# A change to a kernel

A Trainium2 kernel in Tile. Each change is traced through the code before it is run; then its result is given, and at the end why.

## The inputs

The reference program's inputs, by name, type and shape:

~~~text
x: float32 [1, 4096, 512]
ctx_1024: float32 [1, 3202, 512]
itok_BxS2_4_31999: int32 [1, 3202]
ctxb_2048x64: float32 [1, 3202, 64]
L0_xattn_A: float32 [64, 64]
L0_xattn_Bmat: float32 [512, 64]
L0_xattn_Cmat: float32 [64, 512]
L0_xattn_W_in: float32 [512, 512]
L0_xattn_b_in: float32 [512]
L0_xattn_W_qkv: float32 [1536, 512]
L0_xattn_b_qkv: float32 [1536]
L0_xattn_W_o: float32 [512, 512]
L0_xattn_b_o: float32 [512]
L0_xattn_W_prog: float32 [512, 64]
L0_xattn_b_prog: float32 [512]
L0_xattn_g1: float32 [512]
L0_xattn_beta1: float32 [512]
L0_xattn_g2: float32 [512]
L0_xattn_beta2: float32 [512]
~~~

## The kernel

This version passes the check below. Parts that the changes do not touch are left out, as marked.

~~~python
from contextlib import ExitStack
import concourse.bass as bass
import concourse.tile as tile
from concourse import mybir
from concourse.masks import make_identity
from concourse._compat import with_exitstack
F32 = mybir.dt.float32
BF16 = mybir.dt.bfloat16
I32 = mybir.dt.int32
AF = mybir.ActivationFunctionType
ALU = mybir.AluOpType
AX = mybir.AxisListType
PSUM = bass.MemoryType.PSUM
DRAM = bass.MemoryType.DRAM
T, S2, H, NH, HD, NS = 4096, 3202, 512, 8, 64, 64
P = 128
NC = H // P
NCH = 26
CK = 124
NDC = NCH // 2
GC = 4
QB = 512
NQB = T // QB
NT = QB // P
QU = QB // 2
LAG = 3
EPS = 1e-5
L = 16
WARM = 8
NCK = T // L // 2
TOL = 2.0**-21
def keys(c):
    return CK if c < GC else CK - 1
def key0(c):
    return c * (CK - 1) + min(c, GC)
# ... lines 36 to 58 left out
):
    nc = tc.nc
    dram = ctx.enter_context(tc.tile_pool(name="dram", bufs=1, space=DRAM))
    x1d = dram.tile([T, H], F32, name="x1d")
    kd = dram.tile([NC, NDC, P, 2 * CK], F32, name="kd")
    vd = dram.tile([NC, NDC, CK, 2, P], F32, name="vd")
    const = ctx.enter_context(tc.tile_pool(name="const", bufs=1))
    u = const.tile([P, L, NCK], F32, name="u")
    ident = const.tile([P, P], F32, name="ident")
    make_identity(nc, ident)
    ones = const.tile([P, HD], F32, name="ones")
    nc.vector.memset(ones, 1.0)
    neg_half = const.tile([P, 1], F32, name="neg_half")
    nc.gpsimd.memset(neg_half, -0.5)
    g1s = const.tile([P, NC], F32, name="g1s")
    be1s = const.tile([P, NC], F32, name="be1s")
    g2s = const.tile([P, NC], F32, name="g2s")
    be2s = const.tile([P, NC], F32, name="be2s")
    bqkv = const.tile([P, 3 * NC], F32, name="bqkv")
    wc = const.tile([P, NC, NS], F32, name="wc")
    bu = const.tile([P, 1], F32, name="bu")
    rowb = const.tile([P, H], F32, name="rowb")
    modb = const.tile([P, H], F32, name="modb")
    a_t = const.tile([P, P], F32, name="a_t")
    nc.vector.memset(a_t, 0.0)
    actx = ctx.enter_context(ExitStack())
    kv = actx.enter_context(tc.tile_pool(name="kv", bufs=1))
    wq = kv.tile([P, NC, H], F32, name="wq")
    wo = kv.tile([P, NC, H], F32, name="wo")
    ln = actx.enter_context(tc.tile_pool(name="ln", bufs=2))
    def normalize(xt, n, name, later=False, pool=None):
        pool = pool or ln
        st = pool.tile([P, nc.vector.BN_STATS_DIM], F32, tag="st", name=f"st_{name}")
        nc.vector.bn_stats(st[:n], xt[:n])
        mv = pool.tile([P, nc.vector.BN_AGGR_DIM], F32, tag="mv", name=f"mv_{name}")
        nc.vector.bn_aggr(mv[:n], st[:n])
        ve = pool.tile([P, 1], F32, tag="ve", name=f"ve_{name}")
        nc.gpsimd.tensor_scalar(ve[:n], mv[:n, 1:2], EPS, None, ALU.add)
        rstd = pool.tile([P, 1], F32, tag="rstd", name=f"rstd_{name}")
        nc.gpsimd.tensor_tensor(rstd[:n], ve[:n], neg_half[:n], ALU.pow)
        nmr = pool.tile([P, 1], F32, tag="nmr", name=f"nmr_{name}")
        nc.gpsimd.tensor_scalar(
            nmr[:n], mv[:n, 0:1], rstd[:n], -1.0, ALU.mult, ALU.mult
        )
        def scaled():
            xh = pool.tile([P, H], F32, tag="xh", name=f"xh_{name}")
            nc.scalar.activation(
                xh[:n], xt[:n], AF.Identity, bias=nmr[:n], scale=rstd[:n]
            )
            return xh
        return scaled if later else scaled()
    def transposes(pool, tag, xh, n, name):
        tp = pool.tile([P, NC, P], F32, tag=tag, name=f"tp_{name}")
        for c in range(NC):
            nc.tensor.transpose(
                tp[:, c, :n], xh[:n, c * P : (c + 1) * P], ident[:n, :n]
            )
        return tp[:, :, :n]
    xp_ = actx.enter_context(tc.tile_pool(name="xp", bufs=2))
    xnp = actx.enter_context(tc.tile_pool(name="xnp", bufs=2))
    qp = actx.enter_context(tc.tile_pool(name="qp", bufs=6))
    ps_m = actx.enter_context(tc.tile_pool(name="ps_m", bufs=2, space=PSUM))
    qt = {}
    def queries(Q, fetched=None):
        xns = []
        for half in range(2):
            xn = xnp.tile([P, NC, QU], F32, tag="xn", name=f"xn_{Q}_{half}")
            xns.append(xn)
            for t in range(NT // 2):
                r = Q * QB + half * QU + t * P
                if fetched:
                    xt = fetched[:, half * (NT // 2) + t, :]
                else:
                    xt = xp_.tile([P, H], F32, tag="x", name=f"x_{r}", bufs=3)
                    nc.sync.dma_start(xt, x[r : r + P, :])
                    yield False
                scaled = normalize(xt, P, f"x{r}", later=True)
                yield False
                yield False
                xh = scaled()
                yield False
                tp = transposes(ps_m, "m", xh, P, f"x{r}")
                yield True
                nc.scalar.copy(xn[:, :, t * P : (t + 1) * P], tp)
                yield False
                yield False
        for hp in range(NC):
            pq = ps_m.tile([P, 512], F32, tag="m", name=f"pq_{Q}_{hp}")
            for half in range(2):
                for i in range(NC):
                    nc.tensor.matmul(
                        pq[:, half * QU : (half + 1) * QU],
                        wq[:, i, hp * P : (hp + 1) * P],
                        xns[half][:, i, :],
                        start=(i == 0),
                        stop=(i == NC - 1),
                    )
            yield True
            t = qp.tile([P, QB], F32, tag="q", name=f"q_{Q}_{hp}")
            nc.scalar.activation(
                t, pq, AF.Identity, bias=bias[:, hp : hp + 1], scale=HD**-0.5
            )
            qt[Q, hp] = t
            yield False
    prep = ExitStack()
    kps = prep.enter_context(tc.tile_pool(name="kps", bufs=2, space=PSUM))
    wp = prep.enter_context(tc.tile_pool(name="wkv", bufs=1))
    cin = prep.enter_context(tc.tile_pool(name="cin", bufs=3))
    ctp = prep.enter_context(tc.tile_pool(name="cT", bufs=2))
    wsrc = wqkv_t.rearrange("(c p) o -> p c o", p=P)
    bias = const.tile([P, 3 * NC], F32, name="bias")
    wk = wp.tile([P, NC, H], F32, name="wk")
    wv = wp.tile([P, NC, H], F32, name="wv")
    raw = [wp.tile([P, NC, H], F32, name=f"raw_{k}") for k in "qkv"]
    def fetch_w(k, queue, part=slice(0, NC)):
        queue.dma_start(raw[k][:, part], wsrc[:, part, k * H : (k + 1) * H])
    def gain(k, w):
        for i in range(NC):
            nc.vector.tensor_scalar(
                w[:, i, :], raw[k][:, i, :], g1s[:, i : i + 1], None, ALU.mult
            )
    def shift(k):
        pr = ps_m.tile([P, 512], F32, tag="m", name=f"pr_{k}")
        for i in range(NC):
            nc.tensor.matmul(
                pr[0:1, :], be1s[:, i : i + 1], raw[k][:, i, :],
                start=(i == 0), stop=(i == NC - 1),
            )
        yield
        row = wp.tile([1, H], F32, name=f"shift_{k}")
        nc.vector.tensor_copy(row, pr[0:1, :])
        yield
        pb = ps_m.tile([P, 512], F32, tag="m", name=f"pb_{k}")
        for o in range(NC):
            nc.tensor.matmul(
                pb[:, o : o + 1], row[:, o * P : (o + 1) * P], ones[0:1, 0:1],
                start=True, stop=True,
            )
        yield
        nc.vector.tensor_tensor(
            bias[:, k * NC : (k + 1) * NC],
            pb[:, :NC],
            bqkv[:, k * NC : (k + 1) * NC],
            ALU.add,
        )
        yield
    def side():
        fetch_w(0, nc.scalar)
        yield from shift(2)
        win = wp.tile([P, NC, H], F32, name="win")
        nc.scalar.dma_start(win, w_in.rearrange("(c p) i -> p c i", p=P))
        bm = wp.tile([P, NC, NS], F32, name="bm")
        nc.scalar.dma_start(bm, bmat.rearrange("(c p) s -> p c s", p=P))
        bi = wp.tile([P, NC], F32, name="bi")
# ... lines 213 to 215 left out
        cb = wp.tile([P, S2 // P, NS], F32, name="cb")
        a = S2 // P * P
        nc.scalar.dma_start(cb, ctxb[:a, :].rearrange("(p c) d -> p c d", p=P))
        cb2 = wp.tile([S2 - a, NS], F32, name="cb2")
        nc.scalar.dma_start(cb2, ctxb[a:, :])
        x0 = wp.tile([P, NT, H], F32, name="x0")
# ... lines 222 to 225 left out
        wp_t = wp.tile([NS, H], F32, name="wp_t")
        nc.scalar.dma_start(wp_t, wprog_t)
        for k in (0, NS):
            nc.scalar.dma_start(a_t[k : k + NS, k : k + NS], at)
        yield
        nc.scalar.dma_start(wo, wo_t.rearrange("(c p) o -> p c o", p=P))
        pw = ps_m.tile([P, 512], F32, tag="m", name="pw")
        for c in range(NC):
            nc.tensor.matmul(
                pw[:NS, :], bm[:, c, :], win[:, c, :], start=(c == 0), stop=(c == NC - 1)
            )
        yield
        wct = wp.tile([NS, H], F32, name="wct")
        nc.vector.tensor_copy(wct, pw[:NS, :])
        yield
        pt = ps_m.tile([P, NC, P], F32, tag="m", name="pt")
        for i in range(NC):
            nc.tensor.transpose(
                pt[:, i, :NS], wct[:, i * P : (i + 1) * P], ident[:NS, :NS]
            )
        yield
        wcr = wp.tile([P, NC, NS], F32, name="wcr")
        nc.vector.tensor_copy(wcr, pt[:, :, :NS])
        for i in range(NC):
            nc.vector.tensor_scalar(
                wc[:, i, :], wcr[:, i, :], g2s[:, i : i + 1], None, ALU.mult
            )
        yield
        pb = ps_m.tile([P, 512], F32, tag="m", name="pb")
        for c in range(NC):
            nc.tensor.matmul(
                pb[:NS, 0:1], bm[:, c, :], bi[:, c : c + 1], start=(c == 0), stop=False
            )
        for i in range(NC):
# ... lines 260 to 265 left out
        sums = wp.tile([P, NS], F32, name="sums")
        nc.vector.tensor_reduce(sums, cb.rearrange("p c d -> p d c"), AX.X, ALU.add)
        nc.scalar.dma_start(x0, x[:QB, :].rearrange("(t p) h -> p t h", p=P))
        yield
        pm = ps_m.tile([P, 512], F32, tag="m", name="pm")
        for i, t in enumerate((sums, cb2)):
            n = t.shape[0]
            nc.tensor.matmul(
                pm[:NS, 0:1], t, ones[:n, 0:1], start=(i == 0), stop=(i == 1)
            )
        yield
        mean = wp.tile([NS, 1], F32, name="mean")
        nc.vector.tensor_scalar(mean, pm[:NS, 0:1], 1.0 / S2, None, ALU.mult)
        yield
        for dst, terms in (
            (modb, [(mean, wp_t)]),
            (rowb, [(bias[:, 2 * NC + c : 2 * NC + c + 1], wo[:, c, :]) for c in range(NC)]),
        ):
            pr = ps_m.tile([P, 512], F32, tag="m", name="pr")
            for i, (left, right) in enumerate(terms):
                nc.tensor.matmul(
                    pr, left.to_broadcast([left.shape[0], P]), right,
                    start=(i == 0), stop=(i == len(terms) - 1),
                )
# ... lines 290 to 294 left out
    def load_chunk(c):
        if c < NCH:
            n = keys(c)
            xt = cin.tile([CK, H], F32, tag="cx", name=f"cx_{c}", bufs=8)
            nc.sync.dma_start(xt[:n], ctx_in[key0(c) : key0(c) + n, :])
            cxs[c] = xt
    def norm_chunk(c):
        if c < NCH:
            xhs[c] = normalize(cxs.pop(c), keys(c), f"c{c}", pool=cin)
    def turn_chunk(c):
        if c < NCH:
            g, n = c // GC, keys(c)
            if c % GC == 0:
                cts[g] = ctp.tile([P, NC, GC * CK], F32, tag="ct", name=f"ct_{g}")
            o = key0(c) - key0(g * GC)
            copy = nc.vector.tensor_copy if c % 2 else nc.scalar.copy
            copy(cts[g][:, :, o : o + n], transposes(kps, "t", xhs.pop(c), n, f"c{c}"))
    with tc.manual_schedule():
# ... lines 313 to 331 left out
        first = shift(1)
        for c in range(NCH):
# ... lines 334 to 337 left out
            pv = kps.tile([P, 512], F32, tag="v", name=f"pv_{c}")
# ... lines 339 to 347 left out
            vs = cin.tile([CK, NC, P], F32, tag="vs", name=f"vs_{c}")
# ... lines 349 to 362 left out
            for hp in range(NC):
                pk = kps.tile([P, 512], F32, tag="k", name=f"pk_{g}_{hp}")
# ... lines 365 to 372 left out
                ks = cin.tile([P, GC * CK], F32, tag="ks", name=f"ks_{g}_{hp}")
# ... lines 374 to 385 left out
    ps_s = lctx.enter_context(tc.tile_pool(name="ps_s", bufs=2, space=PSUM))
    ps_b = lctx.enter_context(tc.tile_pool(name="ps_b", bufs=1, space=PSUM))
    ps_o = lctx.enter_context(tc.tile_pool(name="ps_o", bufs=1, space=PSUM))
    accp = actx.enter_context(tc.tile_pool(name="accp", bufs=2))
    op = actx.enter_context(tc.tile_pool(name="op", bufs=6))
    small = actx.enter_context(tc.tile_pool(name="small", bufs=2))
    kp = lctx.enter_context(tc.tile_pool(name="kp", bufs=NDC))
    sp_ = lctx.enter_context(tc.tile_pool(name="sp_", bufs=NDC + LAG + 4))
    o_t = {}
    def scores(w, c):
        n, q = keys(2 * c), w["q"]
        s = ps_s.tile([P, 2, 2, QU], F32, tag="s", name=f"s_{w['name']}_{c}")
        for b in range(2):
            for a in range(2):
                r = slice(a * HD, (a + 1) * HD)
                nc.tensor.matmul(
                    s[:n, a, b, :],
                    kts[(*w["at"][:2], c)][r, b * n : (b + 1) * n],
                    q[r],
                    start=True,
                    stop=True,
                )
        t = sp_.tile([CK, 2, 2, QU], F32, tag="s", name=f"p_{w['name']}_{c}")
        w["s"][c] = t
        w["ps"] = s
        nc.scalar.copy(t[:n], s[:n])
    def running(w, c):
        n, s = keys(2 * c), w["ps"]
        if c == 0:
            w["top"] = w["s"][0]
            return
        before = w["top"]
        if c == 1:
            w["top"] = accp.tile([CK, 2, 2, QU], F32, tag="top", name=f"top_{w['name']}")
        nc.vector.tensor_tensor(w["top"][:n], s[:n], before[:n], ALU.max)
    def maximum(w):
        m = small.tile([P, 2, 2], F32, tag="m", name=f"m_{w['name']}")
        tps = []
        for t in range(2):
            tp = ps_m.tile([P, 2, 2, CK], F32, tag="m", name=f"tt_{w['name']}_{t}")
            tps.append(tp)
            for a in range(2):
                for b in range(2):
                    nc.tensor.transpose(
                        tp[:, a, b, :],
                        w["top"][:, a, b, t * P : (t + 1) * P],
                        ident[:CK, :CK],
                    )
        yield
        for t in range(2):
            nc.vector.tensor_reduce(
                m[:, t, :], tps[t].rearrange("p a b k -> p a (b k)"), AX.X, ALU.max
            )
        yield
        mb = ps_b.tile([P, 2, QU], F32, tag="b", name=f"mb_{w['name']}")
        w["mb"] = mb
        for t in range(2):
            for a in range(2):
                nc.tensor.transpose(
                    mb[:CK, a, t * P : (t + 1) * P],
                    m[:, t, a : a + 1].to_broadcast([P, CK]),
                    ident,
                )
    def subtract(w, c):
        n, t = keys(2 * c), w["s"][c]
        nc.vector.tensor_tensor(
            t[:n],
            t[:n],
            w["mb"][:n].unsqueeze(2).to_broadcast([n, 2, 2, QU]),
            ALU.subtract,
        )
    def weights(w, c):
        n, t = keys(2 * c), w["s"][c]
        nc.scalar.activation(t[:n], t[:n], AF.Exp)
        if w["last"] and c in PE_SUMS:
            return
        before = w.get("acc")
        if before is None:
            w["acc"] = t
            return
        if c == 1:
            w["acc"] = accp.tile([CK, 2, 2, QU], F32, tag="acc", name=f"acc_{w['name']}")
        nc.gpsimd.tensor_tensor(w["acc"][:n], t[:n], before[:n], ALU.add)
    def product(w, c):
        n, t = keys(2 * c), w["s"].pop(c)
        if c == 0:
            w["po"] = ps_o.tile([P, 2, QU], F32, tag="o", name=f"po_{w['name']}")
        for b in range(2):
            for a in range(2):
                nc.tensor.matmul(
                    w["po"][a * HD : (a + 1) * HD, 0, :],
                    vts[(*w["at"][:2], c)][:n, b, a * HD : (a + 1) * HD],
                    t[:n, a, b, :],
                    start=(c == 0 and b == 0),
                    stop=(c == NDC - 1 and b == 1),
                )
        if w["last"] and c in PE_SUMS:
            if c == PE_SUMS[0]:
                w["pd"] = ps_m.tile([P, 512], F32, tag="m", name=f"pd_{w['name']}")
            sums(w["pd"], t, n, c == PE_SUMS[0], False)
    def sums(pd, t, n, start, stop):
        for b in range(2):
            for a in range(2):
                nc.tensor.matmul(
                    pd[a * HD : (a + 1) * HD, :QU],
                    ones[:n],
                    t[:n, a, b, :],
                    start=(start and b == 0),
                    stop=(stop and b == 1),
                )
    def finish_last(w):
        Q, hp, half = w["at"]
        o = o_t[Q, hp][:, half * QU : (half + 1) * QU]
        nc.scalar.copy(o, w["po"][:, 0, :])
        sums(w["pd"], w["acc"], CK, False, True)
        rd = op.tile([P, QU], F32, tag="rd", name="rd_last", bufs=1)
        for t in range(2):
            nc.vector.reciprocal(
                rd[:, t * P : (t + 1) * P], w["pd"][:, t * P : (t + 1) * P]
            )
        nc.vector.tensor_tensor(o, o, rd, ALU.mult)
    def finish(w):
        Q, hp, half = w["at"]
        name = w["name"]
        if half == 0:
            o_t[Q, hp] = op.tile([P, QB], F32, tag="o", name=f"o_{Q}_{hp}")
        o = o_t[Q, hp][:, half * QU : (half + 1) * QU]
        nc.scalar.copy(o, w["po"][:, 0, :])
        acc = w["acc"]
        both = accp.tile([CK, 2, QU], F32, tag="both", name=f"both_{name}", bufs=1)
        nc.gpsimd.tensor_tensor(both, acc[:, :, 0, :], acc[:, :, 1, :], ALU.add)
        yield False
        yield False
        pd = ps_m.tile([P, 2, 2, CK], F32, tag="m", name=f"pd_{name}")
        for t in range(2):
            for a in range(2):
                nc.tensor.transpose(
                    pd[:, t, a, :], both[:, a, t * P : (t + 1) * P], ident[:CK, :CK]
                )
        yield True
        rd = small.tile([P, 2, 2], F32, tag="rd", name=f"rd_{name}")
        nc.vector.tensor_reduce(rd, pd, AX.X, ALU.add)
        nc.vector.reciprocal(rd, rd)
        wide = op.tile([P, 2, 2, HD], F32, tag="rd", name=f"wide_{name}", bufs=1)
        nc.scalar.copy(wide, rd.unsqueeze(3).to_broadcast([P, 2, 2, HD]))
        yield False
        yield False
        rb = ps_m.tile([P, 512], F32, tag="m", name=f"rb_{name}")
        for t in range(2):
            nc.tensor.transpose(
                rb[:, t * P : (t + 1) * P],
                wide[:, t].rearrange("p a d -> p (a d)"),
                ident,
            )
        yield True
        nc.vector.tensor_tensor(o, o, rb[:, :QU], ALU.mult)
        yield False
    def project(Q, tiles=range(NT), pools=None):
        xp, n_x, n_t = pools or (xp_, 3, 1)
        for t in tiles:
            r = Q * QB + t * P
            xt = xp.tile([P, H], F32, tag="x", name=f"xr_{r}", bufs=n_x)
            nc.sync.dma_start(xt, x[r : r + P, :])
            yield False
            nc.gpsimd.tensor_tensor(xt, xt, rowb, ALU.add)
            pa = ps_m.tile([P, H], F32, tag="m", name=f"pa_{r}")
            for c in range(NC):
                nc.tensor.matmul(
                    pa,
                    o_t[Q, c][:, t * P : (t + 1) * P],
                    wo[:, c, :],
                    start=(c == 0),
                    stop=(c == NC - 1),
                )
            yield True
            x1 = xp.tile([P, H], F32, tag="x1", name=f"x1_{r}")
            nc.vector.tensor_tensor(x1, pa, xt, ALU.add)
            scaled = normalize(x1, P, f"y{r}", later=True)
            xs = x1
            if Q == NQB - 1:
                nc.gpsimd.tensor_tensor(xt, x1, modb, ALU.add)
                xs = xt
            yield False
            yield False
            yield False
            xh = scaled()
            yield False
            nc.sync.dma_start(x1d[r : r + P, :], xs)
            tp = transposes(ps_m, "m", xh, P, f"y{r}")
            yield True
            xn = xp.tile([P, NC, P], F32, tag="xn2", name=f"xn2_{r}", bufs=n_t)
            nc.scalar.copy(xn, tp)
            yield False
            yield False
            half, c0 = divmod(r // L, NCK)
            hs = slice(half * NS, (half + 1) * NS)
            pu = ps_m.tile([P, P], F32, tag="m", name=f"pu_{r}")
            for c in range(NC):
                nc.tensor.matmul(
                    pu[hs], wc[:, c, :], xn[:, c, :], start=(c == 0), stop=(c == NC - 1)
                )
            yield True
            nc.vector.tensor_scalar(
                u[hs, :, c0 : c0 + P // L].rearrange("s j c -> s c j"),
                pu[hs].rearrange("s (c j) -> s c j", j=L),
                bu[hs],
                None,
                ALU.add,
            )
            yield False
    kts, vts = {}, {}
    def load_k(i, c):
        Q, hp, half = units[i]
        if half == 0:
            t = kp.tile([P, 2 * CK], F32, tag="k", name=f"k_{Q}_{hp}_{c}")
            n = 2 * keys(2 * c)
            nc.sync.dma_start(t[:, :n], kd[hp, c, :, :n])
            kts[Q, hp, c] = t
    def load_v(i, c):
        Q, hp, half = units[i]
        if half == 0:
            t = kp.tile([CK, 2, P], F32, tag="v", name=f"v_{Q}_{hp}_{c}")
            n = keys(2 * c)
            nc.sync.dma_start(t[:n], vd[hp, c, :n])
            vts[Q, hp, c] = t
    units = [(Q, hp, half) for Q in range(NQB) for hp in range(NC) for half in range(2)]
    steps = [(i, c) for i in range(len(units)) for c in range(NDC)]
    AHEAD = 4
    PE_SUMS = range(2, NDC, 2)
    ws, first, rest = {}, [], []
    held = {}
    def at(k):
        if 0 <= k < len(steps):
            return ws[steps[k][0]], steps[k][1]
    def background(more=True):
        for k, g in enumerate((first, rest)):
            for again in range(2):
                if not g or not (more or held.get(k)):
                    break
                was = held.get(k)
                held[k] = next(g[0], None)
                if held[k] is None:
                    g.pop(0)
                    continue
                if not was:
                    break
    with tc.manual_schedule():
        for g in range(AHEAD):
            load_k(*steps[g])
        for g in range(len(steps) + NDC + LAG + 2):
# ... lines 636 to 640 left out
            if g < len(steps):
                i, c = steps[g]
                Q, hp, half = units[i]
                if c == 0:
                    ws[i] = dict(
                        name=f"{Q}_{hp}_{half}", at=units[i], s={}, last=i == len(units) - 1,
                        q=qt[Q, hp][:, half * QU : (half + 1) * QU],
                    )
                    if (hp, half) == (1, 1) and Q + 1 < NQB:
                        rest.append(queries(Q + 1))
            now, prev, sub, exp, mul = at(g), at(g - 1), at(b), at(b - 1), at(b - 2)
            ends = {k: at(g - k)[0] for k in (1, 2, 3) if at(g - k) and at(g - k)[1] == NDC - 1}
            if 3 in ends and sub:
                subtract(*sub)
            if prev:
                running(*prev)
            if exp:
                weights(*exp)
            if now:
                scores(*now)
            if 3 not in ends and sub:
                subtract(*sub)
            if 2 in ends:
                next(ends[2]["max"])
            if mul:
                product(*mul)
                if mul[0]["last"] and mul[1] == NDC - 1:
                    finish_last(mul[0])
                elif mul[1] == NDC - 1:
                    first.append(finish(mul[0]))
                    if mul[0]["at"][1:] == (NC - 1, 1):
                        rest.insert(0, project(mul[0]["at"][0]))
            if 3 in ends:
                next(ends[3]["max"], None)
            background(more=1 not in ends)
            if 1 in ends:
                ends[1]["max"] = maximum(ends[1])
                next(ends[1]["max"])
        while first or rest:
            background()
    lctx.close()
    tp_ = ctx.enter_context(tc.tile_pool(name="tp_", bufs=1))
    x1r = x1d.rearrange("(v c j) o -> v j c o", v=2, j=L)
# ... lines 684 to 686 left out
    def fetch(v, j, c0, c1, name):
        if (v, j) not in rows or c0 == 0:
            rows[v, j] = tp_.tile([P, H], F32, tag="row", name=f"row_{name}_{v}_{j}", bufs=2 * L)
        t = rows[v, j][c0:c1]
        nc.sync.dma_start(t, x1r[v, j, c0:c1])
        if c0 == 0:
            nc.gpsimd.tensor_tensor(t, t, modb[:c1], ALU.add)
    tails = [project(NQB - 1, (t,), (tp_, NT, NT)) for t in range(NT)]
    for g in tails:
        next(g)
    for j in range(L):
        fetch(0, j, 0, NCK, "c")
        fetch(1, j, 0, done, "c")
    while tails:
        for g in list(tails):
            if next(g, None) is None:
                tails.remove(g)
    for j in range(L):
        fetch(1, j, done, NCK, "c")
    sp = tp_
    c2 = sp.tile([P, H], F32, name="c2")
    for k in (0, NS):
        nc.scalar.dma_start(c2[k : k + NS], cmat)
    a_half = sp.tile([P, P], F32, name="a_half")
    nc.vector.tensor_scalar(a_half, a_t, 0.5, None, ALU.mult)
    thp = ctx.enter_context(tc.tile_pool(name="thp", bufs=2))
    ps_z = ctx.enter_context(tc.tile_pool(name="ps_z", bufs=3, space=PSUM))
    ps_y = ctx.enter_context(tc.tile_pool(name="ps_y", bufs=3, space=PSUM))
    us = sp.tile([P, NCK], F32, name="us")
# ... lines 716 to 718 left out
    he = [sp.tile([P, NCK], F32, name=f"he{i}") for i in range(2)]
    h = sp.tile([P, L, NCK], F32, name="h")
    ok = sp.tile([P, NCK], F32, name="ok")
    def move(dst, t):
        nc.vector.tensor_copy(dst[:, 1:], t[:, : NCK - 1])
        nc.vector.tensor_copy(dst[NS:, 0:1], t[:NS, NCK - 1 :])
    def sweep(first, start, name, each=None):
        banks = {}
        for j in range(first, L):
            q = j // 4
            if q not in banks:
                z = ps_z.tile([P, 4, NCK], F32, tag="z", name=f"z_{name}_{q}")
# ... lines 731 to 747 left out
            th = thp.tile([P, NCK], F32, tag="th", name=f"th_{name}_{j}")
# ... lines 749 to 752 left out
    def output(j, name):
        s = thp.tile([P, NCK], F32, tag="st", name=f"st_{name}_{j}")
        nc.vector.scalar_tensor_tensor(s, h[:, j, :], 0.5, u[:, j, :], ALU.mult, ALU.add)
        pys = []
        for v in range(2):
            r = slice(v * NS, (v + 1) * NS)
            py = ps_y.tile([P, H], F32, tag="y", name=f"py_{name}_{j}_{v}")
            pys.append(py)
            nc.tensor.matmul(py, s[r], c2[r], start=True, stop=True)
        for v, py in enumerate(pys):
# ... lines 763 to 772 left out
    top = sp.tile([P, 1], F32, name="top")
# ... lines 774 to 777 left out
    df = sp.tile([P, NCK], F32, name="df")
# ... lines 779 to 784 left out
    bad = sp.tile([P, 1], F32, name="bad")
    nc.vector.tensor_reduce(bad, ok, AX.X, ALU.add, negate=True)
    nc.vector.tensor_scalar(bad, bad, float(NCK), None, ALU.add)
    pbad = ps_y.tile([P, H], F32, tag="y", name="pbad")
    nc.tensor.matmul(pbad[0:1, 0:1], bad, ones[:, 0:1], start=True, stop=True)
    nbad = sp.tile([1, 1], I32, name="nbad")
# ... lines 791 to 801 left out
def _columns(a):
    return a.reshape(-1, P).T
_L = "L0_xattn_"
_INS = [
# ... lines 806 to 824 left out
def kernel(**inputs):
# ... lines 826 to 832 left out
    for name, lay in _INS:
# ... lines 834 to 836 left out
        args.append(
            nc.dram_tensor(
# ... lines 839 to 841 left out
    args.append(nc.dram_tensor("out_dram", (T, H), F32, kind="ExternalOutput").ap())
# ... lines 843 to 847 left out
~~~

## The check

Each version is built for the chip and then run in the instruction-level simulator with its race detector on. The run must end, and the outputs must be finite and agree with the reference within bounds. A version can fail by a data race, a semaphore race, a deadlock, NaN or inf, wrong values, a read of memory that it has not written, or a refusal by the build. The simulator fills memory that was never written with NaN and refuses most reads of bytes that still belong to an earlier tile. Tile gives a tile its slot at its first write; tiles of one tag take their slots in the order in which the code first writes them, while other ready work may be reordered; a deadlock over slots is found when the kernel is built. The race detector takes semaphore waits and drains, with what follows from them, as order. Queue order serves between TensorE's matmuls and transposes, except in the row-tile case below; on another engine it does not order a compute instruction's write after an earlier compute instruction's read, whatever the distance. It also counts as data races, when nothing orders them, two engines on one PSUM bank and 32-partition quadrant, reads included; two matmuls from different row tiles of one tiling mode into one bank and quadrant; and two Pool instructions in which different Q7 cores both read or both write the same 16 partitions, the cores being counted from each operand's start partition. A wait on an engine's compute instruction covers its earlier compute instructions. Most reads of SBUF or PSUM bytes last written under another tensor's name are refused, padding included.

## Change 1, to the kernel above

~~~diff
--- before.py
+++ after.py
@@ -107,6 +107,28 @@
             )
             return xh
         return scaled if later else scaled()
+    def normalized(xt, name, got):
+        xh = ln.tile([P, H], F32, tag="xh", name=f"xh_{name}")
+        total = ln.tile([P, 1], F32, tag="total", name=f"total_{name}")
+        nc.scalar.activation(xh, xt, AF.Identity, accum_out=total)
+        yield "head"
+        mean = ln.tile([P, 1], F32, tag="mean", name=f"mean_{name}")
+        nc.gpsimd.tensor_scalar(mean, total, -1.0 / H, None, ALU.mult)
+        yield "head"
+        yield "head"
+        square = ln.tile([P, 1], F32, tag="square", name=f"square_{name}")
+        nc.scalar.activation(xh, xt, AF.Square, bias=mean, accum_out=square)
+        yield "head"
+        ve = ln.tile([P, 1], F32, tag="ve", name=f"ve_{name}")
+        nc.gpsimd.tensor_scalar(ve, square, 1.0 / H, EPS, ALU.mult, ALU.add)
+        rstd = ln.tile([P, 1], F32, tag="rstd", name=f"rstd_{name}")
+        nc.gpsimd.tensor_tensor(rstd, ve, neg_half, ALU.pow)
+        nmr = ln.tile([P, 1], F32, tag="nmr", name=f"nmr_{name}")
+        nc.gpsimd.tensor_tensor(nmr, mean, rstd, ALU.mult)
+        yield "head"
+        yield "head"
+        nc.scalar.activation(xh, xt, AF.Identity, bias=nmr, scale=rstd)
+        got.append(xh)
     def transposes(pool, tag, xh, n, name):
         tp = pool.tile([P, NC, P], F32, tag=tag, name=f"tp_{name}")
         for c in range(NC):
@@ -115,51 +137,57 @@
             )
         return tp[:, :, :n]
     xp_ = actx.enter_context(tc.tile_pool(name="xp", bufs=2))
-    xnp = actx.enter_context(tc.tile_pool(name="xnp", bufs=2))
+    xnp = actx.enter_context(tc.tile_pool(name="xnp", bufs=1))
     qp = actx.enter_context(tc.tile_pool(name="qp", bufs=6))
-    ps_m = actx.enter_context(tc.tile_pool(name="ps_m", bufs=2, space=PSUM))
+    ps_m = actx.enter_context(tc.tile_pool(name="ps_m", bufs=1, space=PSUM))
+    ps_f = actx.enter_context(tc.tile_pool(name="ps_f", bufs=1, space=PSUM))
+    turns = [ps_m, ps_f]
+    def bank(name, shape=(P, 512)):
+        turns.reverse()
+        return turns[0].tile(list(shape), F32, tag="m", name=name)
     qt = {}
     def queries(Q, fetched=None):
-        xns = []
-        for half in range(2):
-            xn = xnp.tile([P, NC, QU], F32, tag="xn", name=f"xn_{Q}_{half}")
-            xns.append(xn)
-            for t in range(NT // 2):
-                r = Q * QB + half * QU + t * P
-                if fetched:
-                    xt = fetched[:, half * (NT // 2) + t, :]
-                else:
-                    xt = xp_.tile([P, H], F32, tag="x", name=f"x_{r}", bufs=3)
-                    nc.sync.dma_start(xt, x[r : r + P, :])
-                    yield False
-                scaled = normalize(xt, P, f"x{r}", later=True)
-                yield False
-                yield False
-                xh = scaled()
-                yield False
-                tp = transposes(ps_m, "m", xh, P, f"x{r}")
-                yield True
-                nc.scalar.copy(xn[:, :, t * P : (t + 1) * P], tp)
-                yield False
-                yield False
+        xn = xnp.tile([P, NC, QB], F32, tag="xn", name=f"xn_{Q}")
+        def load(t):
+            r = Q * QB + t * P
+            xt = xp_.tile([P, H], F32, tag="x", name=f"x_{r}", bufs=3)
+            nc.sync.dma_start(xt, x[r : r + P, :])
+            return xt
+        for t in range(NT):
+            name = f"x{Q}_{t}"
+            if fetched:
+                xh = normalize(fetched[:, t, :], P, name)
+                yield "pe"
+                tp = transposes(turns[t % 2], "m", xh, P, name)
+            else:
+                xt, got = load(t), []
+                yield "head"
+                yield "head"
+                yield from normalized(xt, name, got)
+                yield "pe"
+                tp = transposes(ps_m, "m", got[0], P, name)
+            yield "head"
+            nc.scalar.copy(xn[:, :, t * P : (t + 1) * P], tp)
         for hp in range(NC):
-            pq = ps_m.tile([P, 512], F32, tag="m", name=f"pq_{Q}_{hp}")
-            for half in range(2):
-                for i in range(NC):
-                    nc.tensor.matmul(
-                        pq[:, half * QU : (half + 1) * QU],
-                        wq[:, i, hp * P : (hp + 1) * P],
-                        xns[half][:, i, :],
-                        start=(i == 0),
-                        stop=(i == NC - 1),
-                    )
-            yield True
+            name = f"pq_{Q}_{hp}"
+            yield "pe"
+            pq = bank(name) if fetched else ps_m.tile([P, 512], F32, tag="m", name=name)
+            for i in range(NC):
+                nc.tensor.matmul(
+                    pq,
+                    wq[:, i, hp * P : (hp + 1) * P],
+                    xn[:, i, :],
+                    start=(i == 0),
+                    stop=(i == NC - 1),
+                )
+                if i < NC - 1 and not fetched:
+                    yield "pe"
+            yield "head"
             t = qp.tile([P, QB], F32, tag="q", name=f"q_{Q}_{hp}")
             nc.scalar.activation(
                 t, pq, AF.Identity, bias=bias[:, hp : hp + 1], scale=HD**-0.5
             )
             qt[Q, hp] = t
-            yield False
     prep = ExitStack()
     kps = prep.enter_context(tc.tile_pool(name="kps", bufs=2, space=PSUM))
     wp = prep.enter_context(tc.tile_pool(name="wkv", bufs=1))
@@ -178,7 +206,7 @@
                 w[:, i, :], raw[k][:, i, :], g1s[:, i : i + 1], None, ALU.mult
             )
     def shift(k):
-        pr = ps_m.tile([P, 512], F32, tag="m", name=f"pr_{k}")
+        pr = bank(f"pr_{k}")
         for i in range(NC):
             nc.tensor.matmul(
                 pr[0:1, :], be1s[:, i : i + 1], raw[k][:, i, :],
@@ -188,7 +216,7 @@
         row = wp.tile([1, H], F32, name=f"shift_{k}")
         nc.vector.tensor_copy(row, pr[0:1, :])
         yield
-        pb = ps_m.tile([P, 512], F32, tag="m", name=f"pb_{k}")
+        pb = bank(f"pb_{k}")
         for o in range(NC):
             nc.tensor.matmul(
                 pb[:, o : o + 1], row[:, o * P : (o + 1) * P], ones[0:1, 0:1],
@@ -229,7 +257,7 @@
             nc.scalar.dma_start(a_t[k : k + NS, k : k + NS], at)
         yield
         nc.scalar.dma_start(wo, wo_t.rearrange("(c p) o -> p c o", p=P))
-        pw = ps_m.tile([P, 512], F32, tag="m", name="pw")
+        pw = bank("pw")
         for c in range(NC):
             nc.tensor.matmul(
                 pw[:NS, :], bm[:, c, :], win[:, c, :], start=(c == 0), stop=(c == NC - 1)
@@ -238,7 +266,7 @@
         wct = wp.tile([NS, H], F32, name="wct")
         nc.vector.tensor_copy(wct, pw[:NS, :])
         yield
-        pt = ps_m.tile([P, NC, P], F32, tag="m", name="pt")
+        pt = bank("pt", (P, NC, P))
         for i in range(NC):
             nc.tensor.transpose(
                 pt[:, i, :NS], wct[:, i * P : (i + 1) * P], ident[:NS, :NS]
@@ -251,7 +279,7 @@
                 wc[:, i, :], wcr[:, i, :], g2s[:, i : i + 1], None, ALU.mult
             )
         yield
-        pb = ps_m.tile([P, 512], F32, tag="m", name="pb")
+        pb = bank("pb")
         for c in range(NC):
             nc.tensor.matmul(
                 pb[:NS, 0:1], bm[:, c, :], bi[:, c : c + 1], start=(c == 0), stop=False
@@ -267,7 +295,7 @@
         nc.vector.tensor_reduce(sums, cb.rearrange("p c d -> p d c"), AX.X, ALU.add)
         nc.scalar.dma_start(x0, x[:QB, :].rearrange("(t p) h -> p t h", p=P))
         yield
-        pm = ps_m.tile([P, 512], F32, tag="m", name="pm")
+        pm = bank("pm")
         for i, t in enumerate((sums, cb2)):
             n = t.shape[0]
             nc.tensor.matmul(
@@ -281,7 +309,7 @@
             (modb, [(mean, wp_t)]),
             (rowb, [(bias[:, 2 * NC + c : 2 * NC + c + 1], wo[:, c, :]) for c in range(NC)]),
         ):
-            pr = ps_m.tile([P, 512], F32, tag="m", name="pr")
+            pr = bank("pr")
             for i, (left, right) in enumerate(terms):
                 nc.tensor.matmul(
                     pr, left.to_broadcast([left.shape[0], P]), right,
@@ -420,10 +448,8 @@
         nc.vector.tensor_tensor(w["top"][:n], s[:n], before[:n], ALU.max)
     def maximum(w):
         m = small.tile([P, 2, 2], F32, tag="m", name=f"m_{w['name']}")
-        tps = []
         for t in range(2):
-            tp = ps_m.tile([P, 2, 2, CK], F32, tag="m", name=f"tt_{w['name']}_{t}")
-            tps.append(tp)
+            tp = ps_f.tile([P, 2, 2, CK], F32, tag="m", name=f"tt_{w['name']}_{t}")
             for a in range(2):
                 for b in range(2):
                     nc.tensor.transpose(
@@ -431,12 +457,11 @@
                         w["top"][:, a, b, t * P : (t + 1) * P],
                         ident[:CK, :CK],
                     )
-        yield
-        for t in range(2):
+            yield
             nc.vector.tensor_reduce(
-                m[:, t, :], tps[t].rearrange("p a b k -> p a (b k)"), AX.X, ALU.max
-            )
-        yield
+                m[:, t, :], tp.rearrange("p a b k -> p a (b k)"), AX.X, ALU.max
+            )
+            yield
         mb = ps_b.tile([P, 2, QU], F32, tag="b", name=f"mb_{w['name']}")
         w["mb"] = mb
         for t in range(2):
@@ -446,6 +471,7 @@
                     m[:, t, a : a + 1].to_broadcast([P, CK]),
                     ident,
                 )
+        yield
     def subtract(w, c):
         n, t = keys(2 * c), w["s"][c]
         nc.vector.tensor_tensor(
@@ -505,50 +531,57 @@
             )
         nc.vector.tensor_tensor(o, o, rd, ALU.mult)
     def finish(w):
+        name, acc = w["name"], w["acc"]
         Q, hp, half = w["at"]
-        name = w["name"]
         if half == 0:
             o_t[Q, hp] = op.tile([P, QB], F32, tag="o", name=f"o_{Q}_{hp}")
         o = o_t[Q, hp][:, half * QU : (half + 1) * QU]
         nc.scalar.copy(o, w["po"][:, 0, :])
-        acc = w["acc"]
         both = accp.tile([CK, 2, QU], F32, tag="both", name=f"both_{name}", bufs=1)
         nc.gpsimd.tensor_tensor(both, acc[:, :, 0, :], acc[:, :, 1, :], ALU.add)
-        yield False
-        yield False
-        pd = ps_m.tile([P, 2, 2, CK], F32, tag="m", name=f"pd_{name}")
+        yield "head"
+        yield "head"
+        yield "head"
+        yield "pe"
+        pd = ps_f.tile([P, 2, 2, CK], F32, tag="m", name=f"pd_{name}")
         for t in range(2):
             for a in range(2):
                 nc.tensor.transpose(
                     pd[:, t, a, :], both[:, a, t * P : (t + 1) * P], ident[:CK, :CK]
                 )
-        yield True
+        yield "head"
         rd = small.tile([P, 2, 2], F32, tag="rd", name=f"rd_{name}")
-        nc.vector.tensor_reduce(rd, pd, AX.X, ALU.add)
+        wide = op.tile([P, 2, 2, HD], F32, tag="rd", name=f"wide_{name}", bufs=1)
+        junk = wide.rearrange("p t a d -> p (t a d)")[:, :CK]
+        for t in range(2):
+            for a in range(2):
+                nc.scalar.activation(
+                    junk, pd[:, t, a, :], AF.Identity, accum_out=rd[:, t, a : a + 1]
+                )
+        yield "head"
         nc.vector.reciprocal(rd, rd)
-        wide = op.tile([P, 2, 2, HD], F32, tag="rd", name=f"wide_{name}", bufs=1)
         nc.scalar.copy(wide, rd.unsqueeze(3).to_broadcast([P, 2, 2, HD]))
-        yield False
-        yield False
-        rb = ps_m.tile([P, 512], F32, tag="m", name=f"rb_{name}")
+        yield "head"
+        yield "pe"
+        rb = ps_f.tile([P, 512], F32, tag="m", name=f"rb_{name}")
         for t in range(2):
             nc.tensor.transpose(
                 rb[:, t * P : (t + 1) * P],
                 wide[:, t].rearrange("p a d -> p (a d)"),
                 ident,
             )
-        yield True
+        yield "head"
         nc.vector.tensor_tensor(o, o, rb[:, :QU], ALU.mult)
-        yield False
-    def project(Q, tiles=range(NT), pools=None):
-        xp, n_x, n_t = pools or (xp_, 3, 1)
+    def project(Q, tiles, pools=None):
+        xp, n_x, n_t, ps = pools or (xp_, 3, 1, ps_m)
         for t in tiles:
             r = Q * QB + t * P
             xt = xp.tile([P, H], F32, tag="x", name=f"xr_{r}", bufs=n_x)
             nc.sync.dma_start(xt, x[r : r + P, :])
-            yield False
+            yield "head"
             nc.gpsimd.tensor_tensor(xt, xt, rowb, ALU.add)
-            pa = ps_m.tile([P, H], F32, tag="m", name=f"pa_{r}")
+            yield "pe"
+            pa = ps.tile([P, H], F32, tag="m", name=f"pa_{r}")
             for c in range(NC):
                 nc.tensor.matmul(
                     pa,
@@ -557,42 +590,42 @@
                     start=(c == 0),
                     stop=(c == NC - 1),
                 )
-            yield True
+                if c < NC - 1:
+                    yield "pe"
+            yield "head"
             x1 = xp.tile([P, H], F32, tag="x1", name=f"x1_{r}")
             nc.vector.tensor_tensor(x1, pa, xt, ALU.add)
-            scaled = normalize(x1, P, f"y{r}", later=True)
-            xs = x1
-            if Q == NQB - 1:
+            if pools:
+                scaled = normalize(x1, P, f"y{r}", later=True)
                 nc.gpsimd.tensor_tensor(xt, x1, modb, ALU.add)
-                xs = xt
-            yield False
-            yield False
-            yield False
-            xh = scaled()
-            yield False
-            nc.sync.dma_start(x1d[r : r + P, :], xs)
-            tp = transposes(ps_m, "m", xh, P, f"y{r}")
-            yield True
+                yield "head"
+                got = [scaled()]
+                nc.sync.dma_start(x1d[r : r + P, :], xt)
+            else:
+                got = []
+                yield "head"
+                nc.sync.dma_start(x1d[r : r + P, :], x1)
+                yield from normalized(x1, f"y{r}", got)
+            yield "pe"
+            tp = transposes(ps, "m", got[0], P, f"y{r}")
+            yield "head"
             xn = xp.tile([P, NC, P], F32, tag="xn2", name=f"xn2_{r}", bufs=n_t)
             nc.scalar.copy(xn, tp)
-            yield False
-            yield False
+            yield "pe"
             half, c0 = divmod(r // L, NCK)
             hs = slice(half * NS, (half + 1) * NS)
-            pu = ps_m.tile([P, P], F32, tag="m", name=f"pu_{r}")
+            pu = ps.tile([P, P], F32, tag="m", name=f"pu_{r}")
             for c in range(NC):
                 nc.tensor.matmul(
                     pu[hs], wc[:, c, :], xn[:, c, :], start=(c == 0), stop=(c == NC - 1)
                 )
-            yield True
-            nc.vector.tensor_scalar(
+            yield "head"
+            nc.scalar.activation(
                 u[hs, :, c0 : c0 + P // L].rearrange("s j c -> s c j"),
                 pu[hs].rearrange("s (c j) -> s c j", j=L),
-                bu[hs],
-                None,
-                ALU.add,
-            )
-            yield False
+                AF.Identity,
+                bias=bu[hs],
+            )
     kts, vts = {}, {}
     def load_k(i, c):
         Q, hp, half = units[i]
@@ -612,23 +645,31 @@
     steps = [(i, c) for i in range(len(units)) for c in range(NDC)]
     AHEAD = 4
     PE_SUMS = range(2, NDC, 2)
-    ws, first, rest = {}, [], []
-    held = {}
+    ws = {}
+    beside = {"finish": [], "a": [], "b": [], "queries": []}
+    waits, owner = {}, []
     def at(k):
         if 0 <= k < len(steps):
             return ws[steps[k][0]], steps[k][1]
-    def background(more=True):
-        for k, g in enumerate((first, rest)):
-            for again in range(2):
-                if not g or not (more or held.get(k)):
-                    break
-                was = held.get(k)
-                held[k] = next(g[0], None)
-                if held[k] is None:
-                    g.pop(0)
-                    continue
-                if not was:
-                    break
+    def advance(k, what):
+        if not beside[k] or waits.get(k, "head") != what:
+            return False
+        waits[k] = next(beside[k][0], None)
+        if waits[k] is None:
+            beside[k].pop(0)
+            waits.pop(k)
+        return True
+    def heads():
+        for k in beside:
+            if advance(k, "head") and owner == [k]:
+                owner.clear()
+    def tail():
+        if advance("finish", "pe"):
+            return
+        for k in owner or ("a", "b", "queries"):
+            if advance(k, "pe"):
+                owner[:] = [k]
+                break
     with tc.manual_schedule():
         for g in range(AHEAD):
             load_k(*steps[g])
@@ -646,38 +687,44 @@
                         name=f"{Q}_{hp}_{half}", at=units[i], s={}, last=i == len(units) - 1,
                         q=qt[Q, hp][:, half * QU : (half + 1) * QU],
                     )
-                    if (hp, half) == (1, 1) and Q + 1 < NQB:
-                        rest.append(queries(Q + 1))
+                    if (hp, half) == (1, 0) and Q + 1 < NQB:
+                        beside["queries"].append(queries(Q + 1))
             now, prev, sub, exp, mul = at(g), at(g - 1), at(b), at(b - 1), at(b - 2)
             ends = {k: at(g - k)[0] for k in (1, 2, 3) if at(g - k) and at(g - k)[1] == NDC - 1}
             if 3 in ends and sub:
                 subtract(*sub)
             if prev:
                 running(*prev)
+            for k in (2, 3):
+                if k in ends:
+                    next(ends[k]["max"])
             if exp:
                 weights(*exp)
+            heads()
             if now:
                 scores(*now)
             if 3 not in ends and sub:
                 subtract(*sub)
-            if 2 in ends:
-                next(ends[2]["max"])
             if mul:
                 product(*mul)
                 if mul[0]["last"] and mul[1] == NDC - 1:
                     finish_last(mul[0])
                 elif mul[1] == NDC - 1:
-                    first.append(finish(mul[0]))
+                    beside["finish"].append(finish(mul[0]))
+                    waits["finish"] = "head"
+                    advance("finish", "head")
                     if mul[0]["at"][1:] == (NC - 1, 1):
-                        rest.insert(0, project(mul[0]["at"][0]))
-            if 3 in ends:
-                next(ends[3]["max"], None)
-            background(more=1 not in ends)
-            if 1 in ends:
-                ends[1]["max"] = maximum(ends[1])
-                next(ends[1]["max"])
-        while first or rest:
-            background()
+                        for k in range(2):
+                            beside["ab"[k]].append(project(mul[0]["at"][0], range(k, NT, 2)))
+            for k in (1, 2, 3):
+                if k in ends:
+                    w = ends[k]
+                    if k == 1:
+                        w["max"] = maximum(w)
+                    next(w["max"])
+            if not ends:
+                tail()
+        assert not any(beside.values()), beside
     lctx.close()
     tp_ = ctx.enter_context(tc.tile_pool(name="tp_", bufs=1))
     x1r = x1d.rearrange("(v c j) o -> v j c o", v=2, j=L)
@@ -691,7 +738,9 @@
         nc.sync.dma_start(t, x1r[v, j, c0:c1])
         if c0 == 0:
             nc.gpsimd.tensor_tensor(t, t, modb[:c1], ALU.add)
-    tails = [project(NQB - 1, (t,), (tp_, NT, NT)) for t in range(NT)]
+    lastx = ExitStack()
+    ps_t = lastx.enter_context(tc.tile_pool(name="ps_t", bufs=5, space=PSUM))
+    tails = [project(NQB - 1, (t,), (tp_, NT, NT, ps_t)) for t in range(NT)]
     for g in tails:
         next(g)
     for j in range(L):
@@ -701,6 +750,7 @@
         for g in list(tails):
             if next(g, None) is None:
                 tails.remove(g)
+    lastx.close()
     for j in range(L):
         fetch(1, j, done, NCK, "c")
     sp = tp_
~~~

### Trace

1. Hunks, in order.
- `normalized`: new generator; ScalarE `accum_out` sums; pool `ln` (bufs=2), tags xh, total, mean, square, ve, rstd, nmr.
- Pools: xnp 2→1 slots, with xn doubled to [P,NC,QB]; ps_m 2→1 bank, new ps_f 1 bank, `bank()` alternating them.
- `queries`: yields "head"/"pe"; without `fetched`, uses ps_m, one pq matmul per "pe".
- Prologue: `shift` and `side` take `bank()`.
- `maximum`: both tp tiles go through ps_f in turn, with five yields.
- `finish`: pd and rb in ps_f; ScalarE sums into rd; junk is a view of wide.
- `project`: tiles 0,2 and 1,3 as generators a and b; ps_m; `normalized`.
- Driver: `beside`, `waits`, `owner`, `heads`, `tail`; queries pushed at (1,0).
- End: ps_t with 5 banks, closed after the tails.

2. PSUM space. Main loop: ps_m 1, ps_f 1, ps_s 2×2 (4 KiB tiles), ps_b 1, ps_o 1: 8 banks. Tails: 2+5=7. After `lastx.close()`: 2+3+3=8. This matches the eight banks of 2 KiB the Trainium skill gives. SBUF for xn is unchanged: 8 KiB against two of 4 KiB.

3. Arithmetic of `normalized`. `mean` holds −sum/H; Square with `bias=mean` sums (x−m)²; ve is that over H plus EPS; nmr = −m·rstd; the last activation gives (x−m)·rstd. In `finish`, each of four ScalarE passes sums 124 columns into one column of rd, before the reciprocal. Values hold. ScalarE reading PSUM and writing SBUF is legal.

4. The step offset b sits in left-out lines 636-640. The printed range ends at g = len+17, and `at(b - 2)` must then reach the last step, so b = g−16; `sp_` with NDC+LAG+4 = 20 slots agrees. Thus a unit ending at step e has its product end at e+18.

5. ps_f: can `maximum` and `finish` hold it together? `ends` covers e+1..e+3, that is g mod 13 in {0,1,2}. `maximum` writes tp0 late at e+1, reduces it early at e+2, writes tp1 late, reduces early at e+3, and writes mb late. `finish`, pushed at residue 4, reaches "pe" at residue 7, is read at 8, writes rb at 10, and is read at 11. The intervals never meet.

6. ps_m: `owner` is set by any "pe" of a, b or queries and cleared only by that generator's next "head", which evacuates the bank. Four matmuls of pa stay together. One slot suffices. The last unit's pd starts long after project(6) drains. The prologue's driver is left out in part; alternating two one-bank pools through `bank()` follows the old two-slot rotation for the tiles of `shift` and `side` themselves in the lines shown.

7. SBUF slots shared by three concurrent generators. xp_ "x" has 3, x1 has 2 (only a and b). `ln` "xh" has 2, yet a, b and queries each write one at their first activation and release it only at the transposes. Can three be live? A count by hand for Q=1 follows, step 0 being its first. Tails run only at residues 3..12, and finish takes 7 and 10.

8. First trips.
- Step 17: a and b (project(0)) pushed. 18 load, 19 add, then both wait "pe".
- a: c0 at 19, c1 at 21, c2 at 22, c3 at 24; x1 at 25; first activation at 26 (xh A1); identity at 32; transposes in the tail of 32.
- b: c0 at 25, then 29, 30, 31; x1 at 32; first activation at 33 (xh B1).
- queries: pushed at 26, first activation at 28 (xh Q1), identity at 34, transposes in the tail of 35.
A1 is released by the PE instruction of 32, so B1 at 33 has a slot. These trips fit.

9. Middle trips.
- a: pu at 34, u and next load at 35, add at 36; c0 37, c1 38, c2 42, c3 43; x1 at 44; first activation at 45 (xh A2).
- b: identity at 39, transposes at 44 (B1 released, so A2 fits), pu at 45, load at 46, add at 47; c0 47, c1 48, c2 50, c3 51.
- queries: copy and load at 36, first activation at 38 (xh Q2, in Q1's slot), identity at 44, then waiting "pe". Tail 44 goes to b, 45 to b, 46 to finish, and from 47 `owner` is b through 51. So Q2 is still untransposed.
- a: identity of A2 at 51, then waiting "pe"; the tail of 51 is b's c3.

10. Step 52: heads clears the owner and writes b's x1. Steps 52, 53 and 54 have residues 0, 1, 2, so `if not ends: tail()` runs no tail. At 53, heads advances b into `normalized`:
`xh = ln.tile([P, H], F32, tag="xh", ...)`
`nc.scalar.activation(xh, xt, AF.Identity, accum_out=total)`
Live at this point: Q2 and A2. Both slots are taken; B2 is a third.

11. Who can free a slot? A2's transposes come first, in the tail of 55 (`for k in owner or ("a", "b", "queries")` picks a); Q2's come later still. So ScalarE's B2 activation at 53 waits for PE work of 55. Does that work reach its turn? scores at 55 takes one of the two ps_s slots, the one used at 53, one of whose readers is `nc.scalar.copy(t[:n], s[:n])` of step 53. That copy is written after `heads()` of step 53, behind the B2 activation. The Trainium skill's PSUM page makes ScalarE's queue strict FIFO, and TensorE's matmuls run in program order.

12. The circle: ScalarE activation B2 (53) → TensorE transposes of A2 (55) → TensorE scores (55) ahead of them → ScalarE copy of 53, behind B2. Could reordering open it? The loop is inside `tc.manual_schedule()`, whose name and the hand-placed lags indicate that written order is kept per engine. Whether the copy could be moved ahead is the one remaining doubt.

13. Other places. xn2 has one slot: a copies at 33 and uses it at 34; b copies and uses it at 45, so no overlap there. o has 6 slots: o(1,2) is first written at 82, after the last pa of project(0) at 51. qt(2,0) is needed at 104; by the count its four matmuls would come at about 80. The tails use ps_t with five banks for four tiles, and `normalize` with `later=True` there. Nothing else fails in these lines.

14. Weighing: the one fault found is the third live "xh" in a two-slot tag, closing a cycle at step 53 of Q=1. It depends on no data and is met while the slots are assigned, before any value is computed. The forecast is a deadlock over slots, found at the build.

Verdict before the run: it deadlocks (chance of passing: 14 in 100).

### Result

The version deadlocked.

~~~text
DeadlockException: Deadlock detected!
Tile xh_y384_4614 (needed by I-4616, InstActivation from kernel.py::113) is waiting for a slot of tag 'xh' of pool 'ln' (bufs=2); all of that tag's slots are held by xh_x2_1_4249, xh_y256_4416.
Tile v_1_2_0_4879 (needed by I-4880, InstDMACopy from kernel.py::642) is waiting for a slot of tag 'v' of pool 'kp' (bufs=13); all of that tag's slots are held by v_1_1_0_4244, v_1_1_10_4493, v_1_1_11_4517, v_1_1_12_4545, v_1_1_1_4265, v_1_1_2_4291, v_1_1_3_4313, v_1_1_4_4339, v_1_1_5_4363, v_1_1_6_4383, v_1_1_7_4410, v_1_1_8_4438, v_1_1_9_4465.
If the tiles on a line above must be live at the same time, raise bufs= for their tag or give some of them another tag.
  line 893, in kernel: with _tile.TileContext(nc) as tc:
~~~

## Trying a fix

Steps 9 to 12 found this: 'xh' of 'ln' has two slots. xh_x2_1_4249 is Q2, xh_y256_4416 is A2, and xh_y384_4614, needed by I-4616, is B2. The 'v' line follows from the blocked products. A repair can stop holding xh between ScalarE and the later transposes.

~~~diff
--- before.py
+++ after.py
@@ -109,7 +109,7 @@
         return scaled if later else scaled()
     def normalized(xt, name, got):
-        xh = ln.tile([P, H], F32, tag="xh", name=f"xh_{name}")
+        j1 = ln.tile([P, H], F32, tag="xh", name=f"j1_{name}")
         total = ln.tile([P, 1], F32, tag="total", name=f"total_{name}")
-        nc.scalar.activation(xh, xt, AF.Identity, accum_out=total)
+        nc.scalar.activation(j1, xt, AF.Identity, accum_out=total)
         yield "head"
         mean = ln.tile([P, 1], F32, tag="mean", name=f"mean_{name}")
@@ -118,5 +118,6 @@
         yield "head"
         square = ln.tile([P, 1], F32, tag="square", name=f"square_{name}")
-        nc.scalar.activation(xh, xt, AF.Square, bias=mean, accum_out=square)
+        j2 = ln.tile([P, H], F32, tag="xh", name=f"j2_{name}")
+        nc.scalar.activation(j2, xt, AF.Square, bias=mean, accum_out=square)
         yield "head"
         ve = ln.tile([P, 1], F32, tag="ve", name=f"ve_{name}")
@@ -128,6 +129,6 @@
         yield "head"
         yield "head"
-        nc.scalar.activation(xh, xt, AF.Identity, bias=nmr, scale=rstd)
-        got.append(xh)
+        nc.scalar.activation(xt, xt, AF.Identity, bias=nmr, scale=rstd)
+        got.append(xt)
     def transposes(pool, tag, xh, n, name):
         tp = pool.tile([P, NC, P], F32, tag=tag, name=f"tp_{name}")
~~~

Each scratch tile now ends with its own ScalarE instruction, so two slots serve three generators and no SBUF is added. The result stays in x or x1 until the transposes: each generator holds at most one, within three x and two x1 slots. The in-place write must also wait for the x1d DMA, issued earlier. By the count, mean, rstd and nmr never need three slots. A hidden race or value fault in the new accumulator sums is the remaining risk. Chance of passing: 77 in 100.

The patched version passed the check.

The pass confirms the cure: both scratch tiles end with their own ScalarE instruction, and nothing is undone, though the patched version was not run on a chip. It was not the only possible repair: the message also names a larger `bufs` or another tag, for which the SBUF room was not counted and no run is shown. It gives up some slack: x or x1 stays live until the transposes, and the last activation in `project` also waits for the x1d DMA. That the 'v' line follows from blocked products rests on left-out load lines and is likely only.

## Why change 1 failed

The deciding rule, which the message bears out: a tile keeps its slot until its last use, so of the tiles that hold a tag's slots, the one to be freed next must not have a last use that itself depends, through data, slots or an engine's order, on the instruction that waits for the slot. Being written later is not enough by itself: the tails write four `xh` tiles before the first one's transposes, outside `tc.manual_schedule()`, and the patched version passes with them. Before the change `background()` advanced only `g[0]` of `rest`, so queries and project were never advanced side by side, and `scaled()` wrote `xh` shortly before its transposes.

On a chip. The build stops while the instructions are being ordered, so no program exists and nothing reaches a chip.

The trace in hindsight. The forecast was right. Step 10 decided it: its third live tile is the one that waited at the build.

Step 4's b = g−16 was inferred from the loop's end, with the lines that set it left out. Step 12 left a doubt about reordering; the result settles it, since no reordering opened the cycle. Step 6 left the prologue open, and the patched version passed through it.

Step 13's xn2 check counted only the first tiles of a and b; the patched version ran the later ones as well and met no deadlock there. The trace did not foresee the waiting 'v' tile, which is likely a consequence. No second fault showed.

To carry over. When a change lets several generators run side by side and moves a tile's first write to the start of its chain, count how many such tiles can be live at once against the tag's `bufs`. Then check whether the work that frees a slot depends on the waiting instruction, through data, other slots or the order of an engine's instructions.
